# Attention stage: tidying of the per-unit step bodies on the scalar, vector and tensor engines, with the vector engine's per-unit work order adjusted

A Trainium2 kernel in raw Bass, reviewed for correctness before it was run.

## The reference

~~~python
import numpy as np
import jax
import jax.numpy as jnp
def _softmax(x, axis=-1):
    return jax.nn.softmax(x, axis=axis)
def _gelu(x):
    return jax.nn.gelu(x, approximate=True)
def _silu(x):
    return jax.nn.silu(x)
def _sigmoid(x):
    return jax.nn.sigmoid(x)
def _layernorm(x, axis=-1, eps=1e-05):
    m = jnp.mean(x, axis=axis, keepdims=True)
    v = jnp.var(x, axis=axis, keepdims=True)
    return (x - m) / jnp.sqrt(v + eps)
def _scatter_add(tgt, idx, src, axis=0):
    return tgt.at[idx].add(src)
def _segment_sum(src, seg, n):
    return jax.ops.segment_sum(src, seg, n)
kernel_name = 'mk_vit_tower_cls_d1_tok_img4096_r4_7762e8'
def setup_inputs(seed: int=0):
    np.random.seed(seed)
    _w = jnp.asarray
    def _rec_inputs():
        import jax
        import jax.numpy as jnp
        _rk = jax.random.key(seed)
        x = -0.0064186 + 0.999588 * jax.random.normal(jax.random.fold_in(_rk, 1), (32, 128, 64, 2), jnp.float32)
        cls_tok = 0.02 * jax.random.normal(jax.random.fold_in(_rk, 5), (1, 1, 1024), jnp.float32)
        return (x, cls_tok)
    x, cls_tok = _rec_inputs()
    def _L0_tok_setup():
        import jax, jax.numpy as jnp
        import numpy as np
        import math
        H, N, C, L_VAL = (128, 64, 1, 1024)
        EPS = 1e-07
        def _reciprocal(x, epsilon):
            xc = jnp.conj(x)
            return xc / (x * xc + epsilon)
        key = jax.random.key(seed)
        k1, k2, k3 = jax.random.split(key, 3)
        log_dt = math.log(0.001) + jax.random.uniform(k1, (H,), dtype=jnp.float32) * (math.log(0.1) - math.log(0.001))
        log_dt = jnp.tile(log_dt[:, None], (1, 2))
        lam_im = jax.random.normal(k2, (N,), dtype=jnp.float32)
        Lambda = jnp.stack([-0.5 * jnp.ones((N,), jnp.float32), lam_im], axis=-1)
        W = jax.random.normal(k3, (C, H, N, 2), dtype=jnp.float32)
        return {'log_dt': log_dt, 'Lambda': Lambda, 'W': W, 'L': L_VAL}
    _L0_tok_all = _L0_tok_setup()
    _L0_tok_in = {k: v for k, v in _L0_tok_all.items() if k in ('log_dt', 'Lambda')}
    del _L0_tok_all
    def _L0_attn_setup():
        import jax, jax.numpy as jnp
        import numpy as np
        import math
        HIDDEN = 1024
        N_HEADS = 32
        N_KV_HEADS = 8
        HEAD_DIM = HIDDEN // N_HEADS
        GROUPS = N_HEADS // N_KV_HEADS
        ROPE_THETA = 10000.0
        TOKEN_BUDGET = 128
        INIT_BUDGET = 128
        RECENT_BUDGET = 128
        CHUNK = 16
        B, S = (1, 512)
        def _rotate_half(x):
            x1, x2 = jnp.split(x, 2, axis=-1)
            return jnp.concatenate([-x2, x1], axis=-1)
        def _rope(seq_len, dtype):
            inv_freq = 1.0 / ROPE_THETA ** (jnp.arange(0, HEAD_DIM, 2, dtype=jnp.float32) / HEAD_DIM)
            freqs = jnp.arange(seq_len, dtype=jnp.float32)[:, None] * inv_freq[None, :]
            emb = jnp.concatenate([freqs, freqs], axis=-1)
            return (jnp.cos(emb).astype(dtype), jnp.sin(emb).astype(dtype))
        key = jax.random.key(seed)
        ks = jax.random.split(key, 5)
        sc = 0.02
        return {'hidden_states': jax.random.normal(ks[0], (B, S, HIDDEN), dtype=jnp.float32), 'wq': jax.random.normal(ks[1], (N_HEADS * HEAD_DIM, HIDDEN), dtype=jnp.float32) * sc, 'wk': jax.random.normal(ks[2], (N_KV_HEADS * HEAD_DIM, HIDDEN), dtype=jnp.float32) * sc, 'wv': jax.random.normal(ks[3], (N_KV_HEADS * HEAD_DIM, HIDDEN), dtype=jnp.float32) * sc, 'wo': jax.random.normal(ks[4], (HIDDEN, N_HEADS * HEAD_DIM), dtype=jnp.float32) * sc}
    _L0_attn_all = _L0_attn_setup()
    _L0_attn_in = {k: v for k, v in _L0_attn_all.items() if k in ('wq', 'wk', 'wv', 'wo')}
    del _L0_attn_all
    def _L0_ffn_setup():
        import jax, jax.numpy as jnp
        import numpy as np
        K, OUT, IN = (4, 1024, 1024)
        key = jax.random.key(seed)
        k1, k2, k3 = jax.random.split(key, 3)
        x = jax.random.normal(k1, (4, 512, IN), dtype=jnp.float32)
        bits = jax.random.randint(k2, (K, OUT, IN), 0, 2)
        bases = (2 * bits - 1).astype(jnp.int8)
        alphas = jax.random.uniform(k3, (K, OUT, 1), dtype=jnp.float32)
        return {'x': x, 'bases': bases, 'alphas': alphas}
    _L0_ffn_all = _L0_ffn_setup()
    _L0_ffn_in = {k: v for k, v in _L0_ffn_all.items() if k in ('bases', 'alphas')}
    del _L0_ffn_all
    return {'x': x, 'cls_tok': cls_tok, 'L0_tok_log_dt': _L0_tok_in['log_dt'], 'L0_tok_Lambda': _L0_tok_in['Lambda'], 'L0_attn_wq': _L0_attn_in['wq'], 'L0_attn_wk': _L0_attn_in['wk'], 'L0_attn_wv': _L0_attn_in['wv'], 'L0_attn_wo': _L0_attn_in['wo'], 'L0_ffn_bases': _L0_ffn_in['bases'], 'L0_ffn_alphas': _L0_ffn_in['alphas']}
def reference(x, cls_tok, L0_tok_log_dt, L0_tok_Lambda, L0_attn_wq, L0_attn_wk, L0_attn_wv, L0_attn_wo, L0_ffn_bases, L0_ffn_alphas):
    import jax
    import jax.numpy as jnp
    def _L0_tok_ref(log_dt, Lambda, W, L):
        import jax, jax.numpy as jnp
        import numpy as np
        import math
        H, N, C, L_VAL = (128, 64, 1, 1024)
        EPS = 1e-07
        def _reciprocal(x, epsilon):
            xc = jnp.conj(x)
            return xc / (x * xc + epsilon)
        Lam = Lambda[:, 0] + 1j * Lambda[:, 1]
        Wc = W[..., 0] + 1j * W[..., 1]
        dt = jnp.exp(log_dt)
        dt_Lambda = dt[:, None, 0] * Lambda[None, :, 0] + 1j * (dt[:, None, 1] * Lambda[None, :, 1])
        pos = jnp.arange(L, dtype=jnp.float32)
        gt0 = (Lam.real > 0).astype(dt_Lambda.real.dtype)
        P_max = jax.lax.stop_gradient(dt_Lambda * (gt0 * (L - 1)))
        dt_Lambda_neg = dt_Lambda * (1 - 2 * gt0)
        num = jnp.exp(dt_Lambda_neg) - 1
        den = jnp.exp(dt_Lambda_neg * L) - 1
        Wc = Wc * num * _reciprocal(den * Lam, EPS)
        P = dt_Lambda[..., None] * pos - P_max[..., None]
        K = jnp.einsum('chn,hnl->chl', Wc, jnp.exp(P))
        return K.real.astype(jnp.float32)
    def _L0_attn_ref(hidden_states, wq, wk, wv, wo):
        import jax, jax.numpy as jnp
        import numpy as np
        import math
        HIDDEN = 1024
        N_HEADS = 32
        N_KV_HEADS = 8
        HEAD_DIM = HIDDEN // N_HEADS
        GROUPS = N_HEADS // N_KV_HEADS
        ROPE_THETA = 10000.0
        TOKEN_BUDGET = 128
        INIT_BUDGET = 128
        RECENT_BUDGET = 128
        CHUNK = 16
        B, S = (1, 512)
        def _rotate_half(x):
            x1, x2 = jnp.split(x, 2, axis=-1)
            return jnp.concatenate([-x2, x1], axis=-1)
        def _rope(seq_len, dtype):
            inv_freq = 1.0 / ROPE_THETA ** (jnp.arange(0, HEAD_DIM, 2, dtype=jnp.float32) / HEAD_DIM)
            freqs = jnp.arange(seq_len, dtype=jnp.float32)[:, None] * inv_freq[None, :]
            emb = jnp.concatenate([freqs, freqs], axis=-1)
            return (jnp.cos(emb).astype(dtype), jnp.sin(emb).astype(dtype))
        b, s, _ = hidden_states.shape
        dtype = hidden_states.dtype
        NEG = jnp.finfo(dtype).min
        q = (hidden_states @ wq.T).reshape(b, s, N_HEADS, HEAD_DIM).transpose(0, 2, 1, 3)
        k = (hidden_states @ wk.T).reshape(b, s, N_KV_HEADS, HEAD_DIM).transpose(0, 2, 1, 3)
        v = (hidden_states @ wv.T).reshape(b, s, N_KV_HEADS, HEAD_DIM).transpose(0, 2, 1, 3)
        cos, sin = _rope(s, dtype)
        q = q * cos[None, None] + _rotate_half(q) * sin[None, None]
        k = k * cos[None, None] + _rotate_half(k) * sin[None, None]
        k = jnp.repeat(k, GROUPS, axis=1)
        v = jnp.repeat(v, GROUPS, axis=1)
        scores = jnp.einsum('bhqd,bhkd->bhqk', q, k) / math.sqrt(HEAD_DIM)
        q_pos = jnp.arange(s)[:, None]
        k_pos = jnp.arange(s)[None, :]
        causal = k_pos <= q_pos
        masked = jnp.where(causal[None, None], scores, NEG)
        pad = -s % CHUNK
        padded = jnp.pad(masked, ((0, 0), (0, 0), (0, 0), (0, pad)), constant_values=NEG)
        n_chunks = (s + pad) // CHUNK
        chunk_max = padded.reshape(b, N_HEADS, s, n_chunks, CHUNK).max(axis=-1)
        k_top = min(max(3, TOKEN_BUDGET // CHUNK), n_chunks)
        _, topk_idx = jax.lax.top_k(chunk_max, k_top)
        chunk_mask = jnp.any(topk_idx[..., None] == jnp.arange(n_chunks), axis=-2)
        tok_mask = jnp.repeat(chunk_mask, CHUNK, axis=-1)[..., :s]
        init_mask = k_pos < INIT_BUDGET
        recent_mask = k_pos > q_pos - RECENT_BUDGET
        allowed = causal[None, None] & (tok_mask | init_mask[None, None] | recent_mask[None, None])
        final = jnp.where(allowed, scores, NEG)
        attn = jax.nn.softmax(final, axis=-1)
        out = jnp.einsum('bhqk,bhkd->bhqd', attn, v)
        out = out.transpose(0, 2, 1, 3).reshape(b, s, N_HEADS * HEAD_DIM)
        return out @ wo.T
    def _L0_ffn_ref(x, bases, alphas):
        import jax, jax.numpy as jnp
        import numpy as np
        K, OUT, IN = (4, 1024, 1024)
        W_q = jnp.sum(alphas * bases.astype(x.dtype), axis=0)
        return jnp.einsum('bsi,oi->bso', x, W_q)
    h = _L0_tok_ref(L0_tok_log_dt, L0_tok_Lambda, x, 1024)
    h = jnp.concatenate([jnp.broadcast_to(cls_tok, (h.shape[0], 1, h.shape[2])), h], axis=1)
    h = h + _L0_attn_ref(_layernorm(h, axis=-1), L0_attn_wq, L0_attn_wk, L0_attn_wv, L0_attn_wo)
    h = h + _L0_ffn_ref(_layernorm(h, axis=-1), L0_ffn_bases, L0_ffn_alphas)
    return h
_drawn_inputs = setup_inputs
def setup_inputs(seed=0):
    import zlib
    import numpy as np
    out = dict(_drawn_inputs(seed))
    spreads = {}
    factors = {}
    for name, (base, spread) in spreads.items():
        noise = np.random.default_rng([zlib.crc32(name.encode()), seed]).standard_normal(out[name].shape)
        drawn = base * np.exp(spread * noise) if base else spread * noise
        out[name] = jnp.asarray(drawn.astype(out[name].dtype))
    for name, factor in factors.items():
        out[name] = (out[name] * factor).astype(out[name].dtype)
    return out
~~~

## The kernel before

This version passed the check below.

Parts that the change does not touch are left out, as marked.

~~~python
import math
from contextlib import ExitStack
import numpy as np
import concourse.bass as bass
from concourse import mybir
F32 = mybir.dt.float32
F32R = mybir.dt.float32r
BF16 = mybir.dt.bfloat16
I8 = mybir.dt.int8
ALU = mybir.AluOpType
ACT = mybir.ActivationFunctionType
AX = mybir.AxisListType
P = 128
NB = 32
T = 128
D = 1024
NS = 64
IC = D // P
HD = 32
GROUPS = 4
KVW = 256
QKV = D + 2 * KVW
NA, NBT = 4, 256
NC, ND = 16, 16
EPS_TOK = 1e-7
EPS_LN = 1e-5
TWO_PI = 2.0 * math.pi
MAGIC = 1.5 * 2.0**23
TURN = 6.283185
NEG = -1.0e30
def host_constants():
# ... lines 32 to 34 left out
    c["exps"] = np.tile(e.astype(np.float32), (P, 1))
# ... lines 36 to 46 left out
    c["rope"] = np.concatenate([np.tile(cos, (4, 1)), np.tile(sin, (4, 1))], axis=1).astype(np.float32)
# ... lines 48 to 53 left out
def position_tables(nc, mem, io):
    OB = D // P
    NK = 4
    NP = 3
    with ExitStack() as ctx:
        sb = lambda n, s, d=F32: ctx.enter_context(nc.sbuf_tensor(n, s, d))
        sem = lambda n: ctx.enter_context(nc.semaphore(n))
        H = P
# ... lines 62 to 81 left out
        F = sb("F", [P, 2, H])
# ... lines 83 to 92 left out
        pW = [ctx.enter_context(nc.psum_tensor(f"t_pW{i}", [P, IC // 2, P], F32)) for i in range(4)]
# ... lines 94 to 125 left out
        def _(sp):
            sp.dma_start(logdt[:], io["log_dt"].partition_broadcast(P)).then_inc(loaded, 16)
            for half in range(2):
                sp.dma_start(lam[NS * half:NS * half + NS, :], io["Lambda"]).then_inc(loaded, 16)
            sp.dma_start(exps[:], io["exps"]).then_inc(loaded, 16)
            sp.dma_start(shifts[:], io["shifts"]).then_inc(loaded, 16)
# ... lines 132 to 146 left out
            for n in range(OB):
# ... lines 148 to 153 left out
                if n < 2:
                    half = slice(NS * n, NS * n + NS)
                    other = slice(NS * (1 - n), NS * (1 - n) + NS)
                    sp.dma_start(mem["w1"][half], io["W"][half]).then_inc(mem["w_loaded"], 16)
                    sp.dma_start(mem["w2"][half], io["W"][other]).then_inc(mem["w_loaded"], 16)
            for i in range(2):
                sp.wait_ge(wo_stored[i], 16 * OB)
                sp.wait_ge(wf_stored[i], 32 * OB)
        @block.tensor
        def _(pe):
            def step(n, i, u):
                pe.wait_ge(cast, n + 1)
                pe.wait_ge(diag_ready, n + 1)
                for q in range(2):
                    need(pe, wf_low, 2 * n + q - 3)
                    for c in range(IC // 2):
                        col = (IC // 2 * q + c) * P
                        for k in range(NK):
                            for part in range(NP):
                                last = nc.tensor.matmul(pW[2 * u + q][:, c, :], base16[u][:, k, col:col + P],
                                                        diag[u][:, NP * k + part, :],
                                                        start=(k + part == 0), stop=(k == NK - 1 and part == NP - 1))
                    last.then_inc(wf_ready, 1)
            for u in range(2):
# ... lines 178 to 182 left out
        def _(pool):
# ... lines 184 to 188 left out
            G_ = nc.gpsimd
# ... lines 190 to 216 left out
        def _(act):
            act.wait_ge(loaded, 80)
            nc.scalar.activation(dt[:], logdt[:], ACT.Exp).then_inc(dt_ready, 1)
            def cast_base(b):
                act.wait_ge(base_loaded[b % 2], 16 * (b // 2 + 1))
# ... lines 222 to 244 left out
            for b in range(OB):
# ... lines 246 to 248 left out
                if b == 0:
                    act.wait_ge(mag_in, 1)
                    nc.scalar.activation(mag[:], mag[:], ACT.Exp).then_inc(mag_ready, 1)
                if b < 3:
                    lo, hi = spans[b]
# ... lines 254 to 260 left out
        def _(dve):
# ... lines 262 to 266 left out
            V = nc.vector
# ... lines 268 to 273 left out
            dve.wait_ge(loaded, 80)
            link(V.tensor_scalar(g[:, 0:1], lam[:, 0:1], 0.0, None, ALU.is_gt))
            V.tensor_scalar(g[:, 1:2], g[:, 0:1], -float(NBT - 1), None, ALU.mult)
            V.tensor_scalar(g[:, 2:3], g[:, 0:1], -float(NBT * (NA - 1)), None, ALU.mult)
            link(V.tensor_scalar(g[:, 3:4], g[:, 0:1], -2.0, 1.0, ALU.mult, ALU.add))
            V.tensor_scalar(eshift[:, 0:NC], exps[:, 0:NC], g[:, 1:2], None, ALU.add)
            V.tensor_copy(eshift[:, NC:NC + ND], exps[:, NC:NC + ND])
            link(V.tensor_scalar(eshift[:, NC + ND:], exps[:, NC + ND:], g[:, 2:3], None, ALU.add))
            dve.wait_ge(dt_ready, 1)
            for i in range(2):
                link(V.tensor_scalar(a[:, i, :], dt[:, i, :], lam[:, i:i + 1], None, ALU.mult))
            link(V.tensor_scalar(turns[:], a[:, 1, :], 1.0 / TWO_PI, None, ALU.mult))
            V.tensor_scalar(z[:, 0], a[:], g[:, 3:4], None, ALU.mult).then_inc(a_ready, 1)
            dve.wait_ge(a_ready, 1)
            V.tensor_scalar(z[:, 1], z[:, 0], float(D), None, ALU.mult).then_inc(z_ready, 1)
            dve.wait_ge(z_ready, 1)
            yy = seg("Y").rearrange("p (s r h) -> p s r h", s=2, r=2)
            V.tensor_scalar(yy[:, 0], z[:, :, 1, :], 1.0 / TWO_PI, None, ALU.mult)
            link(V.tensor_scalar(yy[:, 1], z[:, :, 1, :], 0.5 / TWO_PI, None, ALU.mult))
            def phases(i, base, e0, ne, others):
                link(V.tensor_tensor(grid(seg(base), ne), *outer_of(turns[:], e0, ne), ALU.mult))
                for name, k in others:
                    link(V.tensor_scalar(seg(name), seg(base), shifts[:, k:k + 1], None, ALU.add))
                lo, hi = spans[i]
                x, k = trig[:, lo:hi], whole[:, 0:hi - lo]
# ... lines 299 to 312 left out
            link(V.tensor_tensor(tmp[1][:], yy[:, 1], yy[:, 1], ALU.mult))
            link(V.tensor_scalar(tmp[2][:], em[:], 1.0, None, ALU.add))
            link(V.tensor_tensor(nd_im[:], tmp[2][:], yy[:, 0], ALU.mult))
            link(V.tensor_tensor(tmp[1][:], tmp[1][:], tmp[2][:], ALU.mult))
            link(V.scalar_tensor_tensor(nd_re[:], tmp[1][:], -2.0, em[:], ALU.mult, ALU.add))
            link(V.tensor_scalar(tmp[3][:, 0], nd_im[:, 1], lam[:, 1:2], None, ALU.mult))
            link(V.scalar_tensor_tensor(y[:, 0], nd_re[:, 1], lam[:, 0:1], tmp[3][:, 0], ALU.mult, ALU.subtract))
            link(V.tensor_scalar(tmp[3][:, 1], nd_im[:, 1], lam[:, 0:1], None, ALU.mult))
            link(V.scalar_tensor_tensor(y[:, 1], nd_re[:, 1], lam[:, 1:2], tmp[3][:, 1], ALU.mult, ALU.add))
            link(V.tensor_tensor(y2[:, 0:2], y[:], y[:], ALU.mult))
# ... lines 323 to 344 left out
            link(V.tensor_tensor(t0, t0, t1, ALU.add))
            link(V.tensor_scalar(FA2, t0, shifts[:, 6:7], None, ALU.mult))
            wf_lower(4)
            dve.wait_ge(sin_ready, 2)
# ... lines 349 to 354 left out
def token_kernels(nc, mem, io):
    HC = 4
    CH = P // HC
    PIECE = QKV * IC // CH
    NBUF = 2
    with ExitStack() as ctx:
        sb = lambda n, s, d=F32: ctx.enter_context(nc.sbuf_tensor(n, s, d))
        sem = lambda n: ctx.enter_context(nc.semaphore(n))
        w1, w2 = mem["w1"], mem["w2"]
        B = [sb(f"B{i}", [P, HC * NBT]) for i in range(NBUF)]
        B2 = [sb(f"B2_{i}", [P, HC * NBT]) for i in range(NBUF)]
        G = [sb(f"G{i}", [P, HC * NA * NB]) for i in range(NBUF)]
# ... lines 367 to 369 left out
        ps = [ctx.enter_context(nc.psum_tensor(f"kps{i}", [P, HC * NBT], F32)) for i in range(NBUF)]
# ... lines 371 to 461 left out
        def _(act):
# ... lines 463 to 470 left out
            def step(i, u, j):
                if not (isinstance(i, int) and i + 1 >= CH):
                    upper(i + 1, 1 - u, j + u + 1)
                act.wait_ge(multiplied, i + 1)
                need(act, stored[u], 16 * NA * j)
                nc.scalar.activation(xk[u][:], ps[u][:], ACT.Copy).then_inc(evicted, 1)
                if not (isinstance(i, int) and i + 3 >= CH):
                    load_next(i + 3, 1 - u)
            chunks(act, step, tail=2)
def attention(nc, mem, io):
    PAIRS = NB // 2
    W2 = 2 * T
    SCALE = 1.0 / math.sqrt(HD)
    ITEMS = [
# ... lines 485 to 489 left out
    FIRST = ([("x", -1, q) for q in range(4)] + [("cv",), ("ck",), ("cvt",)]
# ... lines 491 to 493 left out
    NFIRST = len(FIRST)
    assert NFIRST % 2 == 1
    PER_STEP = 20
    LAG = 4
    with ExitStack() as ctx:
        sb = lambda n, s, d=F32: ctx.enter_context(nc.sbuf_tensor(n, s, d))
        sem = lambda n: ctx.enter_context(nc.semaphore(n))
# ... lines 501 to 512 left out
        QT = [sb(f"a_QT{i}", [P, IC, W2]) for i in range(2)]
        KT = [sb(f"a_KT{i}", [P, 2, W2]) for i in range(2)]
        V = [sb(f"a_V{i}", [P, 2, KVW]) for i in range(2)]
# ... lines 516 to 520 left out
        mx = [sb(f"a_mx{i}", [P, 16]) for i in range(2)]
        nm = [sb(f"a_nm{i}", [P, 16]) for i in range(2)]
        sums = [sb(f"a_sums{i}", [P, 16]) for i in range(2)]
        ecls = [sb(f"a_ecls{i}", [P, 16]) for i in range(2)]
        rec = [sb(f"a_rec{i}", [P, 16]) for i in range(2)]
        kcls = sb("a_kcls", [P, 2])
        vcol = sb("a_vcol", [P, 2])
        vrow = sb("a_vrow", [P, KVW])
        pS = [ctx.enter_context(nc.psum_tensor(f"a_pS{j}", [P, 4 * T], F32)) for j in range(4)]
        pT = ctx.enter_context(nc.psum_tensor("a_pT", [P, 4 * T], F32))
        pO = ctx.enter_context(nc.psum_tensor("a_pO", [P, 4 * T], F32))
        pI = [ctx.enter_context(nc.psum_tensor(f"a_pI{j}", [P, 2 * W2], F32))[:, 0:W2] for j in range(2)]
# ... lines 533 to 546 left out
        sin_done = sem("a_sin_done")
        roped = sem("a_roped")
        cls_ready = sem("a_cls_ready")
        scored = sem("a_scored")
# ... lines 551 to 553 left out
        exped = sem("a_exped")
        ecls_ready = sem("a_ecls_ready")
        summed = sem("a_summed")
        rec_ready = sem("a_rec_ready")
# ... lines 558 to 565 left out
        def item_list(t, brings_next=True, brings_rows=True):
            out, n = [], 0
            base = NFIRST + PER_STEP * t
            for u, slot in enumerate(ITEMS):
                for k, item in enumerate(slot):
                    if (item[0] == "x" and brings_rows) or (item[0] != "x" and brings_next):
                        out.append((u, k, item, base + n, (NFIRST + n) % 2))
                        n += 1
            return out
        def slot_items(its, u, *positions):
            return [(item, g, half) for (v, k, item, g, half) in its if v == u and k in positions]
        def steps(engine, step):
            for t in range(2):
# ... lines 579 to 587 left out
        exists = lambda b: not isinstance(b, int) or b < NB
        is_unit = lambda s: not isinstance(s, int) or 0 <= s < 4 * PAIRS
        def earlier(t, u, n):
            return (t, u - n) if u >= n else (t - 1, u - n + 4)
        @block.sync
        def _(sp):
# ... lines 594 to 599 left out
            def load_x(b, par, waits=True):
                if isinstance(b, int) and b == 1:
                    sp.wait_ge(cls_stored, 16)
                sp.wait_ge(xn_ready, b)
# ... lines 604 to 615 left out
            def step(t, par, nxt, rows, norm):
                if isinstance(t, int) and t == PAIRS - 1:
                    load_parts()
                for u in range(4):
                    s = 4 * t + u
                    if is_unit(s - 3):
                        store(s - 3, *earlier(t, u, 3))
                    if u % 2 == 1 and norm:
                        b = norms_batch(t, u) + 1
                        if exists(b):
# ... lines 626 to 635 left out
        def _(pool):
# ... lines 637 to 642 left out
            def rotate(item, g, pair, r, par, buf):
                if item[0] == "q":
                    pool.wait_ge(item_taken, g + 1)
                else:
                    pool.wait_ge(key_ready, 2 * pair + item[1] + 1)
                out = QT[par][:, item[1], :] if item[0] == "q" else KT[par][:, item[1], :]
                both = lambda ap: ap.rearrange("p (b t) -> p b t", b=2)
                sin = rope[:, 1:2, :].broadcast_to([P, 2, T])
                nc.gpsimd.tensor_tensor(both(rs[buf][:]), both(rs[buf][:]), sin, ALU.mult).then_inc(sin_done, 1)
                pool.wait_ge(sin_done, r + 1)
                nc.gpsimd.tensor_tensor(out, rc[buf][:], rs[buf][:], ALU.add).then_inc(roped, 1)
            def normalize(s, par):
                pool.wait_ge(rec_ready, s + 1)
# ... lines 656 to 671 left out
            def step(t, par, nxt, rows, norm):
                its = item_list(t, nxt, rows)
                r = 0
                for u in range(4):
                    for k in range(0, 5, 2):
                        if k == 4 and is_unit(4 * t + u - 1):
                            normalize(4 * t + u - 1, (u + 1) % 2)
                        for item, g, half in slot_items(its, u, k):
                            if item[0] in "qk":
                                rotate(item, g, t + 1, 10 * (t + 1) + r, 1 - par, r % 2)
                                r += 1
                    if u % 2 == 0 and norm and exists(norms_batch(t, u)):
                        root(norms_batch(t, u) + 1)
            steps(pool, step)
        @block.scalar
        def _(act):
            def high(item, g, half, par):
                act.wait_ge(item_ready, g + 1)
                b, q = max(item[1], 0) % 2, item[2]
                nc.scalar.activation(xh[par][:, 2 * q:2 * q + 2, b * T:(b + 1) * T],
                                     pI[half].rearrange("p (i t) -> p i t", i=2), ACT.Copy).then_inc(high_ready, 1)
            def exponentials(s, j, par):
                act.wait_ge(bias_ready, 4 * s + j + 1)
                for m in range(4):
                    i = 4 * j + m
                    v = pr[par][:, i * T:(i + 1) * T]
                    last = nc.scalar.activation(v, v, ACT.Exp, bias=nm[par][:, i:i + 1], scale=SCALE,
                                                accum_out=sums[par][:, i:i + 1])
                last.then_inc(exped, 1)
            def copy_pt(s, j):
                act.wait_ge(pt_ready, 4 * s + j + 1)
                need(act, pv_done, 4 * s + j - 1)
                nc.scalar.activation(pt[j % 2][:], pT[:], ACT.Copy).then_inc(pt_copied, 1)
            for g, item in enumerate(FIRST):
                if item[0] == "x":
                    high(item, g, g % 2, 1 if item[1] < 0 or item[1] > 1 else 0)
            def step(t, par, nxt, rows, norm):
                its = item_list(t, nxt, rows)
                for u in range(4):
                    s = 4 * t + u
                    soft = lambda *js: [exponentials(s - 1, j, (u + 1) % 2) for j in js if is_unit(s - 1)]
                    copies = lambda *js: [copy_pt(s - 2, j) for j in js if is_unit(s - 2)]
                    soft(0)
                    soft(1)
                    [high(item, g, half, par) for item, g, half in slot_items(its, u, 1)]
                    copies(0)
                    soft(2)
                    copies(1)
                    soft(3)
                    nc.scalar.activation(ecls[(u + 1) % 2][:], nm[(u + 1) % 2][:], ACT.Exp).then_inc(ecls_ready, 1) if is_unit(s - 1) else None
                    [high(item, g, half, par) for item, g, half in slot_items(its, u, 3)]
                    copies(2)
                    copies(3)
            steps(act, step)
        @block.vector
        def _(dve):
            V_ = nc.vector
            both = lambda ap: ap.rearrange("p (b t) -> p b t", b=2)
            def statistics(n, par, loads):
                dve.wait_ge(x_loaded[par], 16 * loads)
                for h in range(2):
                    last = V_.bn_stats(stats[:, h, :], xt[par][:, 512 * h:512 * h + 512])
                last.then_inc(stats_ready, 1)
                dve.wait_ge(stats_ready, n + 1)
                need(dve, xn_ready, n)
                hold(dve, passed_vector)
                V_.bn_aggr(mv[:], stats[:]).then_inc(mv_ready, 1)
                dve.wait_ge(mv_ready, n + 1)
                V_.tensor_scalar(mv[:, 1:2], mv[:, 1:2], EPS_LN, None, ALU.add).then_inc(var_eps, 1)
            def normalized(n, par, g_last):
                need(dve, item_ready, g_last + 1)
                dve.wait_ge(rstd_ready, n + 1)
                V_.tensor_scalar(xn[:], xt[par][:], mv[:, 0:1], rstd[:], ALU.subtract, ALU.mult).then_inc(xn_ready, 1)
            def take_rows(item, half, par, n):
                b, q = max(item[1], 0) % 2, item[2]
                dve.wait_ge(high_ready, n + 1)
                hi = xh[par][:, 2 * q:2 * q + 2, b * T:(b + 1) * T].bitcast(F32)
                V_.tensor_tensor(xl[par][:, 2 * q:2 * q + 2, b * T:(b + 1) * T],
                                 pI[half].rearrange("p (i t) -> p i t", i=2), hi,
                                 ALU.subtract).then_inc(item_taken, 1)
            def take(item, g, half, pair, r, par, buf):
                src = pI[half]
                dve.wait_ge(item_ready, g + 1)
                if item[0] == "v":
                    V_.tensor_tensor(V[par][:, item[1], :], src, vrow[:], ALU.subtract).then_inc(item_taken, 1)
                    return
                need(dve, roped, r - 1)
                cos = rope[:, 0:1, :].broadcast_to([P, 2, T])
                V_.tensor_tensor(both(rc[buf][:]), both(src), cos, ALU.mult)
                V_.stream_shuffle(rs[buf][:], src, [(i + HD // 2) % HD for i in range(HD)]).then_inc(item_taken, 1)
                if item[0] == "k":
                    dve.wait_ge(item_taken, g + 1)
                    V_.tensor_scalar(rc[buf][:], rc[buf][:], kcls[:, item[1]:item[1] + 1], None,
                                     ALU.subtract).then_inc(key_ready, 1)
            def mask_scores(s, j, par):
# ... lines 767 to 775 left out
                dve.wait_ge(maxed, 4 * s + j + 1)
                V_.tensor_scalar(nm[par][:, 4 * j:4 * j + 4], mx[par][:, 4 * j:4 * j + 4], -SCALE, 0.0,
                                 ALU.mult, ALU.min).then_inc(bias_ready, 1)
            def reciprocals(s, par):
                dve.wait_ge(exped, 4 * s + 4)
                dve.wait_ge(ecls_ready, s + 1)
                V_.tensor_tensor(sums[par][:], sums[par][:], ecls[par][:], ALU.add).then_inc(summed, 1)
                dve.wait_ge(summed, s + 1)
                V_.reciprocal(rec[par][:], sums[par][:]).then_inc(rec_ready, 1)
            dve.wait_ge(const_loaded, 48)
            rows_par = lambda item: 1 if item[1] < 0 or item[1] > 1 else 0
            last_of = {item[1]: g for g, item in enumerate(FIRST) if item[0] == "x"}
            statistics(0, 1, 1)
# ... lines 789 to 791 left out
            for g, item in enumerate(FIRST):
                if item[0] == "x":
                    take_rows(item, g % 2, rows_par(item), n)
                    n += 1
                    if item[2] == 3:
                        tile = item[1] + 2
                        normalized(tile, (tile - 1) % 2, g)
                        if tile < LAG + 1:
                            statistics(tile + 1, tile % 2, (tile + 1) // 2 + (1 if tile % 2 == 0 else 1))
                    continue
                dve.wait_ge(item_ready, g + 1)
                src = pI[g % 2][:, 0:4].rearrange("p (k t) -> p k t", k=2)[:, :, 0]
                if item[0] == "cv":
                    V_.tensor_copy(vrow[:], pI[g % 2]).then_inc(item_taken, 1)
                elif item[0] == "ck":
                    V_.tensor_copy(kcls[:], src).then_inc(item_taken, 1)
                elif item[0] == "cvt":
                    V_.tensor_copy(vcol[:], src).then_inc(item_taken, 1)
                    dve.wait_ge(item_taken, g + 1)
                    for kb in range(2):
                        V_.tensor_copy(ob[kb][:], vcol[:, kb:kb + 1].broadcast_to([P, 4 * T])).then_inc(o_ready, 1)
                else:
                    take(item, g, g % 2, 0, r, 0, r % 2)
                    r += item[0] != "v"
            def step(t, par, nxt, rows, norm):
                its = item_list(t, nxt, rows)
                r = [0]
                def takes(u, k):
                    for item, g, half in slot_items(its, u, k):
                        if item[0] == "x":
                            take_rows(item, half, par, 20 + 8 * t + 4 * item[1] + item[2])
                        else:
                            take(item, g, half, t + 1, 10 * (t + 1) + r[0], 1 - par, r[0] % 2)
                            r[0] += item[0] != "v"
                for u in range(4):
                    s = 4 * t + u
                    q = (u + 1) % 2
                    soft = lambda *js: [mask_scores(s - 1, j, q) for j in js if is_unit(s - 1)]
                    soft(0)
                    soft(1)
                    takes(u, 0)
                    soft(2)
                    take_output(s - 3, *earlier(t, u, 3)) if is_unit(s - 3) else None
                    takes(u, 1)
                    takes(u, 2)
                    soft(3)
                    reciprocals(s - 1, q) if is_unit(s - 1) else None
                    takes(u, 3)
                    takes(u, 4)
                    b = norms_batch(t, u)
                    if norm and exists(b):
                        bpar = (u // 2 + LAG + 1) % 2
                        if u % 2 == 0:
                            statistics(b + 1, bpar, loads(b, u, t))
                        else:
                            g_last = [g for item, g, _ in slot_items(its, u, 3) if item[0] == "x"]
                            normalized(b + 1, bpar, g_last[0])
            def loads(b, u, t):
                return t + (LAG + 1 + u // 2) // 2 + 1 + (1 if (u // 2 + LAG + 1) % 2 == 1 else 0)
            def take_output(s, t, u):
                dve.wait_ge(pv_done, 4 * s + 4)
                dve.wait_ge(o_stored[u % 2], 16 * (2 * t + u // 2 + 1))
                V_.tensor_scalar(ob[u % 2][:], pO[:], vcol[:, u % 2:u % 2 + 1], None, ALU.add).then_inc(o_ready, 1)
            steps(dve, step)
        @block.tensor
        def _(pe):
            pe.wait_ge(const_loaded, 48)
            def three(out, lhs, rhs):
                n = 3 * IC
                for i in range(IC):
                    for k, (a, b) in enumerate(((0, 0), (0, 1), (1, 0))):
                        last = nc.tensor.matmul(out, lhs(a, i), rhs(b, i), start=(i == 0 and k == 0),
                                                stop=(i == IC - 1 and k == 2))
                return last
            def product(item, g, half, par, all_taken=False):
                need(pe, item_taken, g if all_taken else g - 1)
                out = pI[half]
                X = (xh[par], xl[par])
                W = (wh, wl)
                if item[0] == "x":
                    b, q = max(item[1], 0) % 2, item[2]
                    for i in range(2):
                        last = nc.tensor.transpose(out[:, i * T:(i + 1) * T],
                                                   xn[:, (2 * q + i) * P:(2 * q + i + 1) * P], ident[:])
                elif item[0] == "q":
# ... lines 877 to 881 left out
                elif item[0] in ("v", "cv"):
                    b = item[1] if item[0] == "v" else 0
                    last = three(out, lambda k, i: X[k][:, i, b * T:(b + 1) * T],
                                 lambda k, i: W[k][:, i, D + KVW:D + 2 * KVW])
                else:
                    for kb in range(2):
                        c = D + kb * P + (KVW if item[0] == "cvt" else 0)
                        last = three(out[:, 2 * kb:2 * kb + 2], lambda k, i: W[k][:, i, c:c + P],
                                     lambda k, i: X[k][:, i, 0:2])
                last.then_inc(item_ready, 1)
            def scores(s, u, par):
                b, kb = u // 2, u % 2
                for m in range(4):
# ... lines 895 to 903 left out
            def transposed(s, j, par):
                pe.wait_ge(normed, 4 * s + j + 1)
                need(pe, pt_copied, 4 * s + j)
                for m in range(4):
                    i = 4 * j + m
                    last = nc.tensor.transpose(pT[:, m * T:(m + 1) * T], pr[par][:, i * T:(i + 1) * T], ident[:])
                last.then_inc(pt_ready, 1)
            def weighted(s, j, u, par):
                b, kb = u // 2, u % 2
                pe.wait_ge(pt_copied, 4 * s + j + 1)
                if j == 0:
                    need(pe, o_ready, s + 2)
                c = HD * (4 * kb + j)
                nc.tensor.matmul(pO[HD * j:HD * (j + 1), :], V[par][:, b, c:c + HD], pt[j % 2][:],
                                 start=True, stop=True).then_inc(pv_done, 1)
            for g, item in enumerate(FIRST):
                if item[0] == "x":
                    pe.wait_ge(xn_ready, item[1] + 2)
                    product(item, g, g % 2, 1 if item[1] < 0 or item[1] > 1 else 0)
                else:
                    fresh = FIRST[g - 1][0] == "x"
                    product(item, g, g % 2, 1 if item[0][0] == "c" else 0, all_taken=fresh)
            def step(t, par, nxt, rows, norm):
                its = item_list(t, nxt, rows)
                def products(u, k):
                    for item, g, half in slot_items(its, u, k):
                        if item[0] == "x":
                            pe.wait_ge(xn_ready, 2 * t + LAG + item[1] + 2)
                            product(item, g, half, par)
                        else:
                            product(item, g, half, 1 - par, all_taken=isinstance(g, int) and g == NFIRST)
                for u in range(4):
                    s = 4 * t + u
                    w = earlier(t, u, 2)
                    tr = lambda j: transposed(s - 2, j, u % 2) if is_unit(s - 2) else None
                    wt = lambda j: weighted(s - 2, j, w[1], par if u >= 2 else 1 - par) if is_unit(s - 2) else None
                    products(u, 0)
                    weighted(s - 3, 3, earlier(t, u, 3)[1], par if u >= 3 else 1 - par) if is_unit(s - 3) else None
                    tr(0)
                    products(u, 1)
                    products(u, 2)
                    wt(0)
                    tr(1)
                    products(u, 3)
                    products(u, 4)
                    wt(1)
                    tr(2)
                    (pe.wait_ge(roped, 10 * t + (5 if u == 0 else 10)) if u < 2 and is_unit(s) else None, scores(s, u, par) if is_unit(s) else None)
                    wt(2)
                    tr(3)
            steps(pe, step)
def feed_forward(nc, mem, io):
    TILES = NB + 1
    HALF = D // 2
    with ExitStack() as ctx:
        sb = lambda n, s, d=F32: ctx.enter_context(nc.sbuf_tensor(n, s, d))
        sem = lambda n: ctx.enter_context(nc.semaphore(n))
        mem["wfl"] = sb("g_wfl", [P, IC * D], F32R)[:]
        ident = sb("g_ident", [P, P])
        at = [sb(f"g_at{i}", [P, D]) for i in range(2)]
        x = [sb(f"g_x{i}", [P, D]) for i in range(2)]
        ah = sb("g_ah", [P, IC, T], F32R)
        al = sb("g_al", [P, IC, T], F32R)
        h2 = [sb(f"g_h{i}", [P, D]) for i in range(3)]
        xn = sb("g_xn", [P, D])
        xh = sb("g_xh", [P, IC, T], F32R)
        xl = sb("g_xl", [P, IC, T], F32R)
        stats = sb("g_stats", [P, 2, 6])
        mv = sb("g_mv", [P, 2])
        rstd = sb("g_rstd", [P, 1])
        minus_half = sb("g_minus_half", [P, 1])
        pP = ctx.enter_context(nc.psum_tensor("g_pP", [P, D], F32))
        pX = ctx.enter_context(nc.psum_tensor("g_pX", [P, D], F32))
        pF = ctx.enter_context(nc.psum_tensor("g_pF", [P, D], F32))
        woh, wol, wfh, wfl = (mem[k].rearrange("p (i n) -> p i n", i=IC) for k in ("woh", "wol", "wfh", "wfl"))
        const_loaded = sem("g_const_loaded")
        wfl_loaded = sem("g_wfl_loaded")
        at_loaded = [sem(f"g_at_loaded{i}") for i in range(2)]
        x_loaded = [sem(f"g_x_loaded{i}") for i in range(2)]
        stored = [sem(f"g_stored{i}") for i in range(3)]
        half_ready = sem("g_half_ready")
        ah_ready = sem("g_ah_ready")
        al_ready = sem("g_al_ready")
        projected = sem("g_projected")
# ... lines 988 to 1000 left out
        U = 6
# ... lines 1002 to 1013 left out
        def _(sp):
# ... lines 1015 to 1025 left out
            def step(b, u, i):
                if not (isinstance(b, int) and b + 2 >= TILES):
                    load(b + 2, u)
                sp.wait_ge(y_ready, 2 * (b + 1))
                if isinstance(b, int) and b == NB:
                    sp.dma_start(io["out"][:, 0, :], h2[u % 3][0:NB, :]).then_inc(stored[u % 3], 16)
                else:
                    dst = io["out"][bass.ds(b, 1), 1:T + 1, :].rearrange("o t d -> (o t) d")
                    sp.dma_start(dst, h2[u % 3][:]).then_inc(stored[u % 3], 16)
# ... lines 1035 to 1046 left out
        def _(act):
# ... lines 1048 to 1053 left out
            def step(b, u, i):
                for h in range(2):
                    act.wait_ge(transposed, 2 * b + h + 1)
                    need(act, fed, 2 * b)
                    nc.scalar.activation(xh[:, 4 * h:4 * h + 4, :], pX[:, HALF * h:HALF * (h + 1)].rearrange(
                        "p (i t) -> p i t", i=4), ACT.Copy).then_inc(xh_ready, 1)
                if not (isinstance(b, int) and b + 2 >= TILES):
                    high_attn(b + 2, u, loads_of(u + 2, i))
            tiles(act, step)
        @block.vector
        def _(dve):
            V_ = nc.vector
# ... lines 1066 to 1069 left out
            def residual_and_norm(b, u, i):
# ... lines 1071 to 1085 left out
                dve.wait_ge(mv_ready, b + 1)
                V_.tensor_scalar(mv[:, 1:2], mv[:, 1:2], EPS_LN, None, ALU.add).then_inc(var_eps, 1)
                dve.wait_ge(rstd_ready, b + 1)
                need(dve, transposed, 2 * b)
# ... lines 1090 to 1093 left out
            def step(b, u, i):
                for h in range(2):
                    dve.wait_ge(xh_ready, 2 * b + h + 1)
                    V_.tensor_tensor(xl[:, 4 * h:4 * h + 4, :],
                                     pX[:, HALF * h:HALF * (h + 1)].rearrange("p (i t) -> p i t", i=4),
                                     xh[:, 4 * h:4 * h + 4, :].bitcast(F32), ALU.subtract).then_inc(xl_ready, 1)
                if not (isinstance(b, int) and b + 1 >= TILES):
                    residual_and_norm(b + 1, u + 1, i)
                if not (isinstance(b, int) and b + 2 >= TILES):
                    low_attn(b + 2, u)
                for h in range(2):
# ... lines 1105 to 1109 left out
        def _(pe):
            pe.wait_ge(const_loaded, 16)
            pe.wait_ge(mem["parts_loaded"], 48)
            def three(out, parts, weights, h, done):
                cols = slice(HALF * h, HALF * (h + 1))
                for i in range(IC):
                    for k, (a, b) in enumerate(((0, 0), (0, 1), (1, 0))):
                        last = nc.tensor.matmul(out[:, cols], parts[a][:, i, :], weights[b][:, i, cols],
                                                start=(i == 0 and k == 0), stop=(i == IC - 1 and k == 2))
                last.then_inc(done, 1)
            def project(b):
# ... lines 1121 to 1125 left out
            def step(b, u, i):
                pe.wait_ge(xn_ready, b + 1)
                need(pe, xl_ready, 2 * b)
                for h in range(2):
                    for q in range(4 * h, 4 * h + 4):
                        last = nc.tensor.transpose(pX[:, q * T:(q + 1) * T], xn[:, q * P:(q + 1) * P], ident[:])
                    last.then_inc(transposed, 1)
                if not (isinstance(b, int) and b + 1 >= TILES):
                    project(b + 1)
                pe.wait_ge(xl_ready, 2 * b + 2)
                if isinstance(b, int) and b == 0:
                    pe.wait_ge(wfl_loaded, 16)
                need(pe, y_ready, 2 * b)
# ... lines 1139 to 1141 left out
def build(nc, io):
    with ExitStack() as ctx:
        keep = lambda c, n, s, d=F32: c.enter_context(nc.sbuf_tensor(n, s, d))[:]
        io["x_tok"] = nc.dram_tensor("x_tok", [NB + 1, T, D], F32, kind="Internal").ap()
        io["attn"] = nc.dram_tensor("attn", [NB + 1, P, D], F32, kind="Internal").ap()
        for name in ("woh", "wol", "wfh", "wfl"):
            io[name] = nc.dram_tensor(name, [P, IC, D], F32, kind="Internal").ap()
        mem = {}
        mem["parts_loaded"] = ctx.enter_context(nc.semaphore("parts_loaded"))
        with ExitStack() as tabs:
# ... lines 1152 to 1157 left out
            mem["w_loaded"] = tabs.enter_context(nc.semaphore("w_loaded"))
# ... lines 1159 to 1163 left out
            W = IC * QKV
            region = ctx.enter_context(nc.sbuf_tensor("weights", [P, 2 * W], F32R, side="right"))
# ... lines 1166 to 1171 left out
def kernel(x, cls_tok, L0_tok_log_dt, L0_tok_Lambda, L0_attn_wq, L0_attn_wk, L0_attn_wv, L0_attn_wo,
# ... lines 1173 to 1193 left out
    for name, a in arrays.items():
        io[name] = nc.dram_tensor("in_" + name, a.shape, mybir.dt.from_np(a.dtype), kind="ExternalInput").ap()
    io["out"] = nc.dram_tensor("out_tokens", (NB, T + 1, D), F32, kind="ExternalOutput").ap()
# ... lines 1197 to 1200 left out
~~~

## The change

The step bodies of the attention pipeline are made readable: conditional expressions used as statements become plain `if` blocks, repeated `soft`/`copies` calls are merged, and the row copies on the scalar engine get a `highs` helper. On the vector engine the second row quarter of a unit is now taken before the softmax reciprocals of the previous unit. This returns the `pI` half to the tensor engine sooner, and the arithmetic stays the same.

~~~diff
--- before.py
+++ after.py
@@ -710,19 +710,19 @@
                 for u in range(4):
                     s = 4 * t + u
                     soft = lambda *js: [exponentials(s - 1, j, (u + 1) % 2) for j in js if is_unit(s - 1)]
                     copies = lambda *js: [copy_pt(s - 2, j) for j in js if is_unit(s - 2)]
-                    soft(0)
-                    soft(1)
-                    [high(item, g, half, par) for item, g, half in slot_items(its, u, 1)]
+                    highs = lambda k: [high(item, g, half, par) for item, g, half in slot_items(its, u, k)]
+                    soft(0, 1)
+                    highs(1)
                     copies(0)
                     soft(2)
                     copies(1)
                     soft(3)
-                    nc.scalar.activation(ecls[(u + 1) % 2][:], nm[(u + 1) % 2][:], ACT.Exp).then_inc(ecls_ready, 1) if is_unit(s - 1) else None
-                    [high(item, g, half, par) for item, g, half in slot_items(its, u, 3)]
-                    copies(2)
-                    copies(3)
+                    if is_unit(s - 1):
+                        nc.scalar.activation(ecls[(u + 1) % 2][:], nm[(u + 1) % 2][:], ACT.Exp).then_inc(ecls_ready, 1)
+                    highs(3)
+                    copies(2, 3)
             steps(act, step)
         @block.vector
         def _(dve):
             V_ = nc.vector
@@ -826,18 +826,19 @@
                 for u in range(4):
                     s = 4 * t + u
                     q = (u + 1) % 2
                     soft = lambda *js: [mask_scores(s - 1, j, q) for j in js if is_unit(s - 1)]
-                    soft(0)
-                    soft(1)
+                    soft(0, 1)
                     takes(u, 0)
                     soft(2)
-                    take_output(s - 3, *earlier(t, u, 3)) if is_unit(s - 3) else None
+                    if is_unit(s - 3):
+                        take_output(s - 3, *earlier(t, u, 3))
                     takes(u, 1)
                     takes(u, 2)
                     soft(3)
-                    reciprocals(s - 1, q) if is_unit(s - 1) else None
                     takes(u, 3)
+                    if is_unit(s - 1):
+                        reciprocals(s - 1, q)
                     takes(u, 4)
                     b = norms_batch(t, u)
                     if norm and exists(b):
                         bpar = (u // 2 + LAG + 1) % 2
@@ -937,9 +938,10 @@
                     w = earlier(t, u, 2)
                     tr = lambda j: transposed(s - 2, j, u % 2) if is_unit(s - 2) else None
                     wt = lambda j: weighted(s - 2, j, w[1], par if u >= 2 else 1 - par) if is_unit(s - 2) else None
                     products(u, 0)
-                    weighted(s - 3, 3, earlier(t, u, 3)[1], par if u >= 3 else 1 - par) if is_unit(s - 3) else None
+                    if is_unit(s - 3):
+                        weighted(s - 3, 3, earlier(t, u, 3)[1], par if u >= 3 else 1 - par)
                     tr(0)
                     products(u, 1)
                     products(u, 2)
                     wt(0)
@@ -947,9 +949,12 @@
                     products(u, 3)
                     products(u, 4)
                     wt(1)
                     tr(2)
-                    (pe.wait_ge(roped, 10 * t + (5 if u == 0 else 10)) if u < 2 and is_unit(s) else None, scores(s, u, par) if is_unit(s) else None)
+                    if is_unit(s):
+                        if u < 2:
+                            pe.wait_ge(roped, 10 * t + (5 if u == 0 else 10))
+                        scores(s, u, par)
                     wt(2)
                     tr(3)
             steps(pe, step)
 def feed_forward(nc, mem, io):
~~~

## The check

The check is the build for the chip, then a run in the instruction-level simulator with its race detector on. The run must end, and the outputs must be finite and agree with the reference within bounds. The ways it can end:

A. it passes
B. a data race: two accesses to the same memory (SBUF, PSUM or DRAM) that nothing orders, a PSUM bank conflict among them
C. a semaphore race: a wait that different increments can meet, or an increment or clear that is not ordered with a wait and can change what the wait sees
D. deadlock or hang: instructions wait on each other for ever, whether the build finds the cycle, the simulator stops, or the run times out
E. NaN or inf turns up in an output or on the way
F. wrong values: finite, but they differ from the reference by more than the check allows
G. a read of memory that was never written or still holds another tile's data, or an access out of bounds
H. the build refuses the kernel: no space, an operand or instruction that the hardware rules do not allow, or a check of the builder such as low-precision accumulation
I. the chip stops the program with an error

## The review, before the run

Most of the diff does not change the emitted streams. `soft(0, 1)` iterates `js` in order, so it equals `soft(0)` then `soft(1)`; `copies(2, 3)` likewise. `highs(k)` is called inside the same `u` iteration, so late binding of `u` and `its` cannot bite. On the tensor engine the nested `if is_unit(s): if u < 2:` emits the same `roped` wait and the same `scores` as the old tuple.

The one real reorder is on the vector engine: `takes(u, 3)` now precedes `reciprocals(s - 1, q)`. That place deserves the least trust.

**What sits in position 3.** The scalar engine runs `high` on every item at positions 1 and 3, and Pool rotates only at 0, 2 and 4. So positions 1 and 3 hold only "x" items, 8 of the 20 per step. `takes(u, 3)` is therefore `take_rows`, with the single wait `high_ready >= n + 1`. It has no `roped` or `key_ready` wait.

**Deadlock.**
- `high_ready` comes from `highs(3)`, which follows `soft(3)` and the `ecls` Exp on the scalar engine. Those need `bias_ready` from `mask_scores(s-1, 3)`, which the vector engine issues before `takes(u, 3)`.
- `highs(3)` needs `item_ready` from the tensor engine's `products(u, 3)`, behind `tr(0)`, `wt(0)` and `tr(1)` of unit s-2. Those need `normed` for s-2, hence `rec_ready >= s-1`, which the vector engine produced one step earlier.
- `wt(0)` needs `o_ready >= s`. That is two initial increments plus units 0 to s-3, and `take_output(s - 3, …)` still precedes `takes(u, 1)`.
- `tr(1)` needs `copies(0)`, which precedes `soft(2)` on the scalar engine.
- `product` at position 3 needs `item_taken >= g-1`, so only items through position 1.
- Pool blocks on `rec_ready` in `normalize(s-1)` at k == 4, after rotating positions 0 and 2. Nothing on the path to `takes(u, 3)` waits for that normalize or for the position-4 rotation. No cycle.
- `takes(u, 4)` needs `roped >= r-1`, at the latest the rotation two q/k items back. That is position 0 of the same step or earlier, before `normalize`. `reciprocals` is issued before `takes(u, 4)` anyway.

**Counts.** The order of takes stays 0, 1, 2, 3, 4, so the n-th `item_taken` still belongs to item n. `exped` (4 per unit), `ecls_ready`, `summed` and `rec_ready` (1 per unit) keep one producer each and the same totals. In the tail steps without rows, position 3 is empty and the order is as before.

**sums, ecls, rec, nm.**
- `reciprocals(s-1)` still waits `exped >= 4s` and `ecls_ready >= s`, and still precedes `mask_scores(s, …)`.
- The next scalar write of the same parity of `sums` and `ecls` is for unit s+1, behind `bias_ready` from a later vector instruction, as before.
- The rewrite of `rec` now has more vector waits in front of it than before, so its ordering against Pool's read is not weakened.
- `nm` is rewritten for s+1 only after the `ecls_ready` wait.

**xh, xl, pI.**
- `take_rows` loses the preceding `exped`/`ecls_ready` waits, but it touches only `pI[half]`, `xh[par]` and `xl[par]`.
- The read of `xh` and the shared read of the `pI` bank are ordered behind the scalar copy by `high_ready`.
- The old readers of `xl[par]` are earlier tensor-engine products, ordered through `item_ready` and then `high_ready`.
- The two halves are separate [P, 512] fp32 tensors, one 2 KiB bank each, so taking one half earlier cannot collide with a product into the other. The product that reuses a half still waits on `item_taken`.

**Same-engine hazards.** The in-place add into `sums` keeps its `summed` wait before `V_.reciprocal`. Neither neighbour, `take_rows` or position 4, reads or writes `sums`, `ecls` or `rec`.

**Statistics and norms.** `normalized` and `statistics` stay after `takes(u, 4)`. Pool's `root` for an even u still follows a `rec_ready` that the vector engine can produce.

**Numerics, shapes, space.** Operands, dtypes and allocations are unchanged and no accumulation is reordered.

The remaining doubt is in elided lines: `mask_scores`, `hold` and `ITEMS`. The positions in `ITEMS` are pinned by how the other engines use them.

Chances: A 94%, B 2%, C 0.5%, D 2%, E 0.3%, F 0.5%, G 0.2%, H 0.4%, I 0.1%.

Forecast: A.

## The result

The version passed the check.

## Which parts matter

Each of these was run through the same check:

- the change without its part at lines 721 to 724 (from `nc.scalar.activation(ecls[(u + 1) % 2][:], nm[(u + 1) % 2][:], ACT.Exp`) of the kernel before: passed the check
- the change without its part at lines 951 to 951 (from `(pe.wait_ge(roped, 10 * t + (5 if u == 0 else 10)) if u < 2 and is_uni`) of the kernel before: passed the check

## Why

The vector engine's stream is the only one whose order changes. `reciprocals(s - 1, q)` now follows `takes(u, 3)`; everything else is respelled. `soft(0, 1)` and `copies(2, 3)` walk `js` in the old order. `highs` is called in the iteration that defines it. The nested `if is_unit(s)` on the tensor engine issues the same wait and the same `scores`.

**No cycle through the moved call.** In code order, the vector engine now meets the wait on `high_ready` in `take_rows` before it issues `reciprocals(s - 1, q)`. That wait is met by the scalar engine's `highs(3)`, after its `soft(3)`. The scalar engine needs `bias_ready` from `mask_scores(s - 1, 3)`, which stands earlier in the vector stream, and `item_ready` from the tensor engine's `products(u, 3)`.

On the tensor engine, `tr(0)`, `wt(0)` and `tr(1)` come first, for unit s-2, behind one `weighted` of unit s-3. The work of s-2 needs Pool's `normalize` of s-2, which waits for `rec_ready` at s-1. The vector engine gave that in the previous unit.

`wt(0)` needs `o_ready` at (s-2)+2 = s. Two initial increments and those of units 0 to s-3 make s, and `take_output(s - 3, …)` stands before `takes(u, 1)`.

The margin is the two-unit lag. Had the tensor engine transposed unit s-1 ahead of `products(u, 3)`, it would wait for `normed` of s-1. Pool would then wait for a `rec_ready` that the vector engine had not yet reached, and the ring would close (not run).

**Buffers around the softmax sums.**
- `dve.wait_ge(exped, 4 * s + 4)` and `dve.wait_ge(ecls_ready, s + 1)` moved together with the reads of `sums` and `ecls`. Leaving them off would leave nothing shown that orders the add behind the scalar engine's writes in a step without row items, where position 3 is empty (not run).
- The next write of the same parity is for unit s+1. It waits for `bias_ready` from a later `mask_scores`, so it cannot pass the add.
- `rec[par]` was last read by Pool for unit s-3. `take_output` waits `dve.wait_ge(pv_done, 4 * s + 4)` for that unit. The weighted products it counts follow `pt_copied`, `pt_ready` and `normed`, and the call still precedes `reciprocals`. The lines in `normalize` that read `rec` and raise `normed` are left out, so the last link is taken from the names.

**Row quarters taken earlier.** `take_rows` touches `pI[half]`, `xh` and `xl` only. `high_ready` orders it behind the scalar engine's copy of the same half. A product that uses the half again passes `need(pe, item_taken, …)`. The take order is unchanged, so each `item_taken` count still stands for the same item.

**What the runs settle.** The full version passed. It also passed with the scalar-engine tail restored, and with the old `roped`/`scores` expression restored. Neither part carries the outcome, as expected of rewrites with the same stream. All three passing runs contain the reorder, and the kernel before passed without it, so both orders hold in the simulator.

No run separates the vector part from the others or tests how far the call could move. Most of `mask_scores` and `normalize`, the definitions of `need` and `hold`, and `ITEMS` are left out, so the argument is not closed at those places. No timing is shown, so a gain from the new order is not established.

## On a chip

The earlier take can change which PSUM accesses overlap: the vector engine reads one `pI` half while the tensor engine may write the other and the scalar engine may read `pT`. The Trainium skill's page "PSUM — Partial Sum Buffer" says two engines on one bank and quadrant at once raise an error on the chip; the stage's eight 2 KiB PSUM tensors (`pS`, `pT`, `pO`, `pI`) fill the 16 KiB of a partition, so if they do not overlap each has a bank of its own. Whether the new order is faster rests on nothing shown.

## The review in hindsight

The forecast was right. The step that decided it was tracing `takes(u, 3)` back to its producers and finding that the tensor engine's softmax work ahead of `products(u, 3)` belongs to unit s-2 or earlier: "hence `rec_ready >= s-1`, which the vector engine produced one step earlier". The `o_ready` count of s for `wt(0)` closed the other branch.

One step was weaker than it needed to be. For `rec` the review said only that its rewrite "now has more vector waits in front of it than before, so its ordering against Pool's read is not weakened". That compares with the old version and does not name what orders the two. The printed code does, up to the left-out lines of `normalize`: `take_output(s - 3, …)` waits for `pv_done` of the same-parity unit before `reciprocals(s - 1, q)`. The conclusion stands.

## What to carry to other kernels

When a call that produces a semaphore is moved past a wait on the same engine, trace that wait through every engine and check which unit each link belongs to; the move closes a ring if any link needs the count now produced later. Move a call's waits together with its reads, and find the line that orders the next write of each buffer instead of only comparing with the old order. When conditional expressions become blocks, check that the emitted instruction order and conditions are the same.
